# A change to a kernel

A Trainium2 kernel in Tile for eight cores. Each change is traced through the code before it is run; then its result is given, and at the end why.

## The reference

~~~python
import numpy as np
import jax
import jax.numpy as jnp
def _softmax(x, axis=-1):
    return jax.nn.softmax(x, axis=axis)
def _gelu(x):
    return jax.nn.gelu(x, approximate=True)
def _silu(x):
    return jax.nn.silu(x)
def _sigmoid(x):
    return jax.nn.sigmoid(x)
def _layernorm(x, axis=-1, eps=1e-05):
    m = jnp.mean(x, axis=axis, keepdims=True)
    v = jnp.var(x, axis=axis, keepdims=True)
    return (x - m) / jnp.sqrt(v + eps)
def _scatter_add(tgt, idx, src, axis=0):
    return tgt.at[idx].add(src)
def _segment_sum(src, seg, n):
    return jax.ops.segment_sum(src, seg, n)
kernel_name = 'mk_seq_postln_d1_jaxref_r8_d7400a'
def setup_float32(seed: int=0):
    np.random.seed(seed)
    _w = jnp.asarray
    def _L0_attn_setup():
        import jax, jax.numpy as jnp
        import numpy as np
        B, N, D, H = (8, 128, 128, 16)
        HD = D // H
        SCALE = HD ** (-0.5)
        key = jax.random.key(0)
        k1, k2, k3, k4, k5 = jax.random.split(key, 5)
        return {'x': jax.random.normal(k1, (B, N, D), dtype=jnp.float32), 'qkv_w': jax.random.normal(k2, (3 * D, D), dtype=jnp.float32) * 0.02, 'qkv_b': jax.random.normal(k3, (3 * D,), dtype=jnp.float32) * 0.02, 'fc_w': jax.random.normal(k4, (D, D), dtype=jnp.float32) * 0.02, 'fc_b': jax.random.normal(k5, (D,), dtype=jnp.float32) * 0.02}
    _L0_attn_in = _L0_attn_setup()
    def _L0_ffn_setup():
        import jax, jax.numpy as jnp
        import numpy as np
        D_IN, D_HID = (128, 512)
        def _ternary(key, shape):
            return jax.random.randint(key, shape, -1, 2).astype(jnp.float32)
        def _tlin(x, w, s):
            return jnp.einsum('bsi,oi->bso', x, w) * s
        key = jax.random.key(0)
        ks = jax.random.split(key, 12)
        inv = lambda fan: 1.0 / np.sqrt(fan).astype(np.float32)
        return {'x': jax.random.normal(ks[0], (4, 256, D_IN), dtype=jnp.float32), 'w1_w': _ternary(ks[1], (D_HID, D_IN)), 'w1_s': jax.random.uniform(ks[2], (D_HID,), dtype=jnp.float32) * inv(D_IN), 'w2_w': _ternary(ks[3], (D_HID, D_IN)), 'w2_s': jax.random.uniform(ks[4], (D_HID,), dtype=jnp.float32) * inv(D_IN), 'h1_w': _ternary(ks[5], (D_HID, D_HID)), 'h1_s': jax.random.uniform(ks[6], (D_HID,), dtype=jnp.float32) * inv(D_HID), 'h2_w': _ternary(ks[7], (D_HID, D_HID)), 'h2_s': jax.random.uniform(ks[8], (D_HID,), dtype=jnp.float32) * inv(D_HID), 'w3_w': _ternary(ks[9], (D_IN, D_HID)), 'w3_s': jax.random.uniform(ks[10], (D_IN,), dtype=jnp.float32) * inv(D_HID)}
    _L0_ffn_in = _L0_ffn_setup()
    _d = {'L0_attn_x': _L0_attn_in['x'], 'L0_attn_qkv_w': _L0_attn_in['qkv_w'], 'L0_attn_qkv_b': _L0_attn_in['qkv_b'], 'L0_attn_fc_w': _L0_attn_in['fc_w'], 'L0_attn_fc_b': _L0_attn_in['fc_b'], 'L0_ffn_w1_w': _L0_ffn_in['w1_w'], 'L0_ffn_w1_s': _L0_ffn_in['w1_s'], 'L0_ffn_w2_w': _L0_ffn_in['w2_w'], 'L0_ffn_w2_s': _L0_ffn_in['w2_s'], 'L0_ffn_h1_w': _L0_ffn_in['h1_w'], 'L0_ffn_h1_s': _L0_ffn_in['h1_s'], 'L0_ffn_h2_w': _L0_ffn_in['h2_w'], 'L0_ffn_h2_s': _L0_ffn_in['h2_s'], 'L0_ffn_w3_w': _L0_ffn_in['w3_w'], 'L0_ffn_w3_s': _L0_ffn_in['w3_s']}
    _x0 = _d['L0_attn_x']
    _d['L0_attn_x'] = jax.random.normal(jax.random.fold_in(jax.random.key(0), 1), (4, 512, 128), dtype=_x0.dtype)
    del _x0
    return _d
def reference_float32(L0_attn_x, L0_attn_qkv_w, L0_attn_qkv_b, L0_attn_fc_w, L0_attn_fc_b, L0_ffn_w1_w, L0_ffn_w1_s, L0_ffn_w2_w, L0_ffn_w2_s, L0_ffn_h1_w, L0_ffn_h1_s, L0_ffn_h2_w, L0_ffn_h2_s, L0_ffn_w3_w, L0_ffn_w3_s):
    def _L0_attn_ref(x, qkv_w, qkv_b, fc_w, fc_b):
        import jax, jax.numpy as jnp
        import numpy as np
        B, N, D, H = (8, 128, 128, 16)
        HD = D // H
        SCALE = HD ** (-0.5)
        b, n, d = x.shape
        qkv = (jnp.einsum('bnd,ed->bne', x, qkv_w) + qkv_b).reshape(b, n, H, 3 * HD)
        q, k, v = jnp.split(qkv, 3, axis=-1)
        q = q.transpose(0, 2, 1, 3)
        k = k.transpose(0, 2, 1, 3)
        v = v.transpose(0, 2, 1, 3)
        attn = jax.nn.softmax(jnp.einsum('bhqd,bhkd->bhqk', q, k) * SCALE, axis=-1)
        out = jnp.einsum('bhqk,bhkd->bhqd', attn, v)
        out = out.transpose(0, 2, 1, 3).reshape(b, n, d)
        return jnp.einsum('bnd,ed->bne', out, fc_w) + fc_b + x
    def _L0_ffn_ref(x, w1_w, w1_s, w2_w, w2_s, h1_w, h1_s, h2_w, h2_s, w3_w, w3_s):
        import jax, jax.numpy as jnp
        import numpy as np
        D_IN, D_HID = (128, 512)
        def _ternary(key, shape):
            return jax.random.randint(key, shape, -1, 2).astype(jnp.float32)
        def _tlin(x, w, s):
            return jnp.einsum('bsi,oi->bso', x, w) * s
        h = jax.nn.silu(_tlin(x, w1_w, w1_s)) * _tlin(x, w2_w, w2_s)
        h = jax.nn.gelu(_tlin(h, h1_w, h1_s), approximate=False)
        h = jax.nn.gelu(_tlin(h, h2_w, h2_s), approximate=False)
        return _tlin(h, w3_w, w3_s)
    x = L0_attn_x
    x = _layernorm(x + _L0_attn_ref(x, L0_attn_qkv_w, L0_attn_qkv_b, L0_attn_fc_w, L0_attn_fc_b), axis=-1)
    x = _layernorm(x + _L0_ffn_ref(x, L0_ffn_w1_w, L0_ffn_w1_s, L0_ffn_w2_w, L0_ffn_w2_s, L0_ffn_h1_w, L0_ffn_h1_s, L0_ffn_h2_w, L0_ffn_h2_s, L0_ffn_w3_w, L0_ffn_w3_s), axis=-1)
    return x
_drawn_inputs = setup_float32
def setup_float32(seed=0):
    import zlib
    import numpy as np
    out = dict(_drawn_inputs(seed))
    spreads = {}
    factors = {'L0_attn_qkv_w': 8.0,
     'L0_attn_qkv_b': 8.0,
     'L0_attn_fc_w': 8.0,
     'L0_attn_fc_b': 5.495,
     'L0_ffn_w1_w': 8.0,
     'L0_ffn_w1_s': 8.0,
     'L0_ffn_w2_w': 8.0,
     'L0_ffn_w2_s': 8.0,
     'L0_ffn_h1_w': 8.0,
     'L0_ffn_h1_s': 8.0,
     'L0_ffn_h2_w': 8.0,
     'L0_ffn_h2_s': 8.0,
     'L0_ffn_w3_w': 8.0,
     'L0_ffn_w3_s': 8.0}
    for name, (base, spread) in spreads.items():
        noise = np.random.default_rng([zlib.crc32(name.encode()), seed]).standard_normal(out[name].shape)
        drawn = base * np.exp(spread * noise) if base else spread * noise
        out[name] = jnp.asarray(drawn.astype(out[name].dtype))
    for name, factor in factors.items():
        out[name] = (out[name] * factor).astype(out[name].dtype)
    return out
def setup_inputs():
    return {k: jnp.asarray(v).astype(jnp.bfloat16) for k, v in setup_float32(0).items()}
def reference(**inputs):
    out = reference_float32(**{k: v.astype(jnp.float32) for k, v in inputs.items()})
    return jax.tree.map(lambda v: v.astype(jnp.bfloat16), out)
~~~

## The kernel

This version passes the check below.

~~~python
import contextlib
import math
import concourse.bass as bass
import concourse.tile as tile
from concourse import mybir
from concourse.libnrt import ArmIdentity
from concourse.kernels.custom_comms.operand import get_peer_info
AF = mybir.ActivationFunctionType
OP = mybir.AluOpType
AX = mybir.AxisListType
ENG = mybir.EngineType
F32 = mybir.dt.float32
BF = mybir.dt.bfloat16
SCALE = 8 ** -0.5
EPS = 1e-5
SHIFT = 70.0 / SCALE
ARMS = 128
GROW = 1.0234375
L_MIN = 1e-34
def input_shard_spec():
    batch = ("core_a", "core_b")
    spec = {"L0_attn_x": (batch, None, None)}
    for n in ("w1", "w2"):
        spec[f"L0_ffn_{n}_w"] = (batch, None)
        spec[f"L0_ffn_{n}_s"] = (batch,)
    for n in ("h1", "h2"):
        spec[f"L0_ffn_{n}_w"] = (batch, "hbm")
        spec[f"L0_ffn_{n}_s"] = (batch,)
    return spec
def _rank_addr(arm, r):
    want = arm.logical - arm.logical % 8 + r
    for k in range(ARMS):
        a = ArmIdentity(k, n=ARMS)
        if a.logical == want and a.pa.rid == arm.pa.rid:
            return a.pa
    raise ValueError(want)
def kernel(tc, ins, outs):
    nc = tc.nc
    out = outs[0]
    with tc.sbuf_pool(name="cst", bufs=1) as cst, tc.sbuf_pool(name="wrk", bufs=2) as wrk, \
            tc.sbuf_pool(name="pp", bufs=1) as pp, \
            tc.psum_pool(name="ps", bufs=2) as ps:
        order = {ENG.PE, ENG.Activation, ENG.DVE, ENG.Pool, ENG.SP}
        k = _Kernel(tc, nc, ins, cst, wrk, ps, pp)
        with contextlib.ExitStack() as spool:
            k.pss = spool.enter_context(tc.psum_pool(name="pss", bufs=2))
            with tc.manual_schedule(engines=order):
                k.start()
                k.front()
            with tc.manual_schedule(engines={ENG.Activation}):
                k.attend()
                spool.close()
                k.clear()
                with tc.collective(replica_groups=[list(range(8))], shared_outs=[k.every[:]], sems=1) as cc, \
                        tc.psum_pool(name="pst", bufs=4, reuse_waits="tile") as k.pst:
                    k.cc = cc
                    k.tail()
        o2 = out[:, :, :].rearrange("b (r p t) e -> p (b r) t e", r=2, p=128)
        nc.sync.dma_start(out=o2[:, 0], in_=k.mine[:])
        nc.sync.dma_start(out=o2[:, 1:8], in_=k.every[:, 1:8])
class _Kernel:
    def __init__(self, tc, nc, ins, cst, wrk, ps, pp):
        self.tc, self.nc, self.ins, self.cst, self.wrk, self.ps, self.pp = tc, nc, ins, cst, wrk, ps, pp
    def c(self, shape, name, dt=BF):
        return self.cst.tile(shape, dt, name=name)
    def ld(self, eng, shape, name, src):
        t = self.c(shape, name)
        eng.dma_start(out=t[:], in_=src)
        return t
    def start(self):
        nc, ins, g, v = self.nc, self.ins, self.nc.gpsimd, self.nc.vector
        self.hb = nc.tensor.partition_id() % 2
        x = ins["L0_attn_x"]
        self.xk = self.ld(nc.sync, [128, 2, 2, 128], "xk", x[0, :, :].rearrange("(h p t) d -> p h t d", h=2, p=128))
        self.wn = self.ld(nc.scalar, [96, 4, 128], "wn", ins["L0_attn_qkv_w"][:, :].rearrange("(c p) d -> p c d", p=96))
        nc.scalar.preload_act_table_set("natural_log_exp_and_others")
        col = lambda n: ins[n].rearrange("(p o) -> p o", p=128)
        self.brow0 = self.ld(nc.sync, [1, 384], "brow0", ins["L0_attn_qkv_b"].rearrange("(o e) -> o e", o=1))
        self.raw = self.c([128, 768], "raw")
        self.sraw = self.c([128, 4], "sraw")
        o = 0
        for i, n in enumerate(("w1", "w2", "h1", "h2")):
            w = ins[f"L0_ffn_{n}_w"]
            nc.sync.dma_start(out=self.raw[:, o:o + w.shape[1]], in_=w[:, :])
            o += w.shape[1]
        for i, n in enumerate(("w1", "w2", "h1", "h2")):
            nc.sync.dma_start(out=self.sraw[:, i:i + 1], in_=col(f"L0_ffn_{n}_s"))
        self.s3 = self.ld(nc.sync, [128, 1], "s3", col("L0_ffn_w3_s"))
        self.n3 = self.ld(nc.sync, [128, 512], "n3", ins["L0_ffn_w3_w"][:, :])
        self.vb = self.c([128, 128], "vb")
        self.fcb = self.c([128, 128], "fcb")
        vb = dict(out=self.vb[:, 0:1], in_=ins["L0_attn_qkv_b"].rearrange("(h s j) -> h j s", s=3, j=8)[:, :, 2])
        self.fcw = self.ld(nc.sync, [128, 128], "fcw", ins["L0_attn_fc_w"][:, :])
        self.zz = self.c([128, 512], "zz")
        v.memset(self.zz[:], 0.0)
        self.wTp = self.c([128, 2, 8, 32], "wTp")
        v.memset(self.wTp[:], 0.0)
        self.bpad = self.c([1, 8, 32], "bpad")
        v.memset(self.bpad[:], 0.0)
        v.memset(self.bpad[:, :, 16:18], -SHIFT)
        self.one1 = self.c([1, 128], "one1")
        v.memset(self.one1[:], 1.0)
        self.every = self.c([128, 8, 2, 128], "every")
        self.mine = self.c([128, 2, 128], "mine")
        self.x1T = self.c([128, 256], "x1T")
        self.r2 = [self.c([128, 2, 256], f"r2{i}") for i in range(2)]
        self.pt3 = [self.c([128, 1024], f"p{i}") for i in range(3)]
        self.ident = ident = self.c([128, 128], "ident")
        g.memset(ident[:], 0.0)
        hm = self.hm = self.c([128, 4, 2], "hm", F32)
        g.memset(hm[:], 1.0)
        spr = self.c([128, 4, 2], "spr", F32)
        g.memset(spr[:], 0.0)
        self.selN = self.c([128, 4, 32], "selN")
        g.memset(self.selN[:], 0.0)
        g.affine_select(out=ident[:], in_=ident[:], compare_op=OP.not_equal, fill=1.0, base=0,
                        pattern=[[-1, 128]], channel_multiplier=1)
        g.affine_select(out=hm[:], in_=hm[:], compare_op=OP.is_ge, fill=0.0, base=0,
                        pattern=[[-32, 4], [-8, 2]], channel_multiplier=1)
        g.affine_select(out=hm[:], in_=hm[:], compare_op=OP.is_ge, fill=0.0, base=7,
                        pattern=[[32, 4], [8, 2]], channel_multiplier=-1)
        g.affine_select(out=spr[:], in_=spr[:], compare_op=OP.not_equal, fill=1.0, base=-16,
                        pattern=[[-32, 4], [-1, 2]], channel_multiplier=1)
        g.tensor_scalar(self.selN[:, :, 16:18], hm[:], GROW, None, op0=OP.mult)
        self.tiny = self.c([128, 1], "tiny", F32)
        g.memset(self.tiny[:], 1e-30)
        self.eps = self.c([128, 1], "eps", F32)
        g.memset(self.eps[:], EPS)
        self.lm = self.c([128, 3], "lm", F32)
        self.lrow = self.c([128, 16, 9], "lrow")
        g.memset(self.lrow[:], 0.0)
        g.memset(self.lrow[0:1, :, 8:9], 1e-37)
        self.row01 = self.c([128, 128], "row01")
        g.memset(self.row01[:], 0.0)
        g.memset(self.row01[0:2], 1.0)
        self.nhalf = self.c([128, 1], "nhalf", F32)
        g.memset(self.nhalf[:], -0.5)
        self.vaug = self.c([128, 4, 16, 9], "vaug")
        g.memset(self.vaug[:, :, :, 8:9], 1.0)
        hs = self.c([128, 8], "hs")
        g.tensor_tensor(hs[:], hm[:].rearrange("p g j -> p (g j)"), spr[:].rearrange("p g j -> p (g j)"), op=OP.add)
        self.mk = self.c([128, 8, 128], "mk")
        g.tensor_copy(self.mk[:], hs[:].unsqueeze(2).to_broadcast([128, 8, 128]))
        self.kneg = self.c([128, 1], "kneg", F32)
        v.tensor_reduce(out=self.kneg[:], in_=spr[:].rearrange("p g j -> p (g j)"), axis=AX.X, op=OP.add, negate=True)
        for z in (self.vb, self.fcb):
            v.memset(z[:], 0.0)
        nc.sync.dma_start(**vb)
        nc.sync.dma_start(out=self.fcb[:, 0:1], in_=col("L0_attn_fc_b"))
    def dummy(self, k, n=256):
        for _ in range(k):
            self.nc.tensor.matmul(self.dm[:, 0:n], lhsT=self.zz[:, 0:128], rhs=self.zz[:, 0:n], start=True, stop=True)
    def front(self):
        nc, ps, wrk, v, a, pe = self.nc, self.ps, self.wrk, self.nc.vector, self.nc.scalar, self.nc.tensor
        ident, wTp, vaug = self.ident, self.wTp, self.vaug
        self.dmk = None
        self.sp, self.pt, self.o, self.ab, self.on, self.y, self.oT, self.x1, self.dg = {}, {}, {}, {}, {}, {}, {}, {}, {}
        self.th, self.u, self.bs, self.g, self.r1, self.h = {}, {}, {}, {}, {}, {}
        self.dm = ps.tile([128, 512], F32, name="dm", tag="o")
        pe.matmul(self.dm[:, 0:256], lhsT=self.zz[:, 0:128], rhs=self.zz[:, bass.ds(self.hb * 256, 256)], start=True, stop=True)
        self.dummy(3)
        xp = ps.tile([128, 512], BF, name="xp", tag="m")
        for i in range(4):
            pe.transpose(xp[:, i * 128:(i + 1) * 128], self.xk[:, i // 2, i % 2, :], ident[:])
        self.xT = xT = self.c([128, 576], "xT")
        v.memset(xT[:, 512:576], 0.0)
        v.tensor_copy(xT[:, 0:512], xp[:])
        a.copy(self.bpad[:, :, 0:16].rearrange("o h (a j) -> o h a j", a=2),
               self.brow0[:].rearrange("o (h a s j) -> o s h a j", a=2, s=3, j=8)[:, 0])
        wp = [ps.tile([128, 192], BF, name="wp0", tag="m"), self.pss.tile([128, 192], BF, name="wp1", tag="s")]
        for i in range(4):
            pe.transpose(wp[i // 2][:, 96 * (i % 2):96 * (i % 2) + 96], self.wn[:, i, :], ident[0:96, 0:96])
        qp0 = ps.tile([128, 258], F32, name="qp0", tag="o")
        for i in range(2):
            pe.matmul(qp0[:, 256 + i:257 + i], lhsT=self.bpad[:, 4 * i:4 * i + 4].rearrange("o g r -> o (g r)"),
                      rhs=self.one1[:, 0:1], start=True, stop=True)
        wpv = [w[:].rearrange("d (h a s j) -> d s h a j", a=2, s=3, j=8) for w in wp]
        wto = lambda q, i: wTp[:, q, 4 * i:4 * i + 4, 0:16].rearrange("d h (a j) -> d h a j", a=2)
        v.tensor_copy(wto(1, 0), wpv[0][:, 1])
        a.copy(wto(0, 0), wpv[0][:, 0])
        v.tensor_copy(wto(1, 1), wpv[1][:, 1])
        v.tensor_copy(wto(0, 1), wpv[1][:, 0])
        bcol = self.bcol = self.c([128, 2], "bcol", F32)
        v.tensor_copy(bcol[:], qp0[:, 256:258])
        wTv = self.c([128, 128], "wTv")
        for i in range(2):
            a.copy(wTv[:, 64 * i:64 * i + 64].rearrange("d (h j) -> d h j", j=8),
                   wp[i][:].rearrange("d (h s j) -> d s h j", s=3, j=8)[:, 2])
        kT = self.kT = [self.c([128, 512], f"kT{i}") for i in range(2)]
        qm = self.qm = [[self.c([128, 2, 4, 128], f"qm{i}{t}") for t in range(2)] for i in range(2)]
        selN = self.selN[:].rearrange("p g r -> p (g r)")
        def projk(i, dst):
            pe.matmul(dst, lhsT=wTp[:, 1, 4 * i:4 * i + 4].rearrange("d g r -> d (g r)"), rhs=xT[:, 0:512], start=True, stop=True)
        def projq(i, dst):
            pe.matmul(dst, lhsT=wTp[:, 0, 4 * i:4 * i + 4].rearrange("d g r -> d (g r)"),
                      rhs=xT[:, bass.ds(self.hb * 256, 256)], start=True, stop=True)
        def qfin(i, t, src, ct):
            xq = wrk.tile([128, 128], BF, name=f"xq{i}{t}", tag="xq")
            if i == 0:
                v.scalar_tensor_tensor(out=xq[:], in0=src, scalar=bcol[:, 0:1], in1=ct, op0=OP.add, op1=OP.add)
            else:
                v.tensor_tensor(xq[:], src, ct, op=OP.add)
            for hq in range(2):
                v.tensor_tensor(qm[i][t][:, hq], xq[:].unsqueeze(1).to_broadcast([128, 4, 128]),
                                self.mk[:, 4 * hq:4 * hq + 4], op=OP.mult)
        qsq = [self.c([128, 256], f"qsq{i}") for i in range(2)]
        ksq = [self.c([128, 512], f"ksq{i}") for i in range(2)]
        k2 = [self.c([128, 1], f"k2{i}", F32) for i in range(2)]
        kp = self.pss.tile([128, 2, 512], F32, name="kp", tag="s")
        projk(0, kp[:, 0])
        projq(0, qp0[:, 0:256])
        vp = self.pss.tile([128, 2, 512], F32, name="vp", tag="s")
        projk(1, vp[:, 1])
        kn = ps.tile([128, 512], F32, name="kn0", tag="m")
        for w in (slice(0, 256), slice(256, 512)):
            a.activation(ksq[0][:, w], kp[:, 0, w], AF.Square)
            pe.matmul(kn[:, w], lhsT=selN, rhs=ksq[0][:, w], start=True, stop=True)
        a.activation(qsq[0][:], qp0[:, 0:256], AF.Square, bias=bcol[:, 0:1])
        a.activation(kT[0][:], kp[:, 0], AF.Identity, bias=self.kneg[:])
        qn0 = ps.tile([128, 256], F32, name="qn0", tag="m")
        pe.matmul(qn0[:], lhsT=selN, rhs=qsq[0][:], start=True, stop=True)
        v.tensor_reduce(out=k2[0][:], in_=kn[:], axis=AX.X, op=OP.max)
        v.tensor_scalar(kT[1][:], vp[:, 1], self.kneg[:], None, op0=OP.add)
        qp1 = ps.tile([128, 256], F32, name="qp1", tag="m")
        projq(1, qp1[:])
        self.dummy(2)
        for kt in range(4):
            pe.matmul(vp[:, 0, kt * 128:(kt + 1) * 128], lhsT=xT[:, kt * 128:(kt + 1) * 128], rhs=wTv[:], start=True, stop=True)
        lq = [self.c([128, 128], f"lq{t}", F32) for t in range(2)]
        ct = [self.c([128, 128], f"ct{t}") for t in range(2)]
        for t in range(2):
            a.activation(lq[t][:], qn0[:, 128 * t:128 * t + 128], AF.Ln, bias=self.tiny[:], scale=k2[0][:])
            a.activation(ct[t][:], lq[t][:], AF.Exp, scale=0.5)
        a.copy(vaug[:, :, :, 0:8], vp[:, 0].rearrange("p (k h j) -> p k h j", k=4, j=8))
        a.activation(ksq[1][:], kT[1][:], AF.Square)
        self.consts2()
        self.dummy(2)
        self.wprep()
        qfin(0, 0, qp0[:, 0:128], ct[0][:])
        self.S(0)
        self.S(1)
        self.oinit(0)
        self.wevac()
        qs1 = self.c([128, 256], "qs1", F32)
        v.tensor_scalar(qs1[:], qp1[:], bcol[:, 1:2], None, op0=OP.add)
        v.tensor_tensor(qsq[1][:], qs1[:], qs1[:], op=OP.mult)
        kn1 = ps.tile([128, 512], F32, name="kn1", tag="m")
        pe.matmul(kn1[:], lhsT=selN, rhs=ksq[1][:], start=True, stop=True)
        qn1 = ps.tile([128, 256], F32, name="qn1", tag="m")
        pe.matmul(qn1[:], lhsT=selN, rhs=qsq[1][:], start=True, stop=True)
        v.tensor_reduce(out=k2[1][:], in_=kn1[:], axis=AX.X, op=OP.max)
        qk1 = self.c([128, 256], "qk1", F32)
        v.tensor_scalar(qk1[:], qn1[:], k2[1][:], 1e-30, op0=OP.mult, op1=OP.add)
        qfin(0, 1, qp0[:, 128:256], ct[1][:])
        self.share()
        self.attend = lambda: self._attend(locals_)
        locals_ = dict(qfin=qfin, qk1=qk1, qs1=qs1)
    def _attend(self, d):
        ps, v, a, pe = self.ps, self.nc.vector, self.nc.scalar, self.nc.tensor
        qfin, qk1, qs1 = (d[n] for n in "qfin qk1 qs1".split())
        ct1 = self.c([128, 256], "ct1")
        def guard_s1():
            a.activation(qk1[:], qk1[:], AF.Ln)
            a.activation(ct1[:], qk1[:], AF.Exp, scale=0.5)
        def qfin1(t):
            return lambda: qfin(1, t, qs1[:, 128 * t:128 * t + 128], ct1[:, 128 * t:128 * t + 128])
        acts = {2: guard_s1}
        def bias():
            self.bprep()
            qfin1(1)()
            self.bevac()
        def ys():
            self.yalloc()
            self.ypre()
        fill = {
            1: [self.fcprep], 2: [bias], 3: [qfin1(0), self.w3prep], 6: [ys],
            7: [lambda: self.norm(1), lambda: self.low(1)], 8: [lambda: self.onT(1)],
            9: [lambda: self.fc(1), lambda: self.stats(1)], 10: [lambda: self.diag(1, self.rs)],
            11: [lambda: self.norm(0), lambda: self.x1t(1), lambda: self.low(0)],
            12: [lambda: self.keep(1)], 14: [lambda: self.keep(2), lambda: self.x1t(0)],
        }
        pre = {12: [lambda: self.onT(0)]}
        first = {11: [lambda: self.AV(11)], 13: [lambda: self.fc(0), lambda: self.ln1(0)]}
        with self.tc.manual_schedule(engines={ENG.PE, ENG.Activation, ENG.DVE, ENG.Pool}):
            for n in range(16):
                self.EX(n)
                if n in acts:
                    acts[n]()
                for f in first.get(n, []):
                    f()
                if n + 2 < 16:
                    self.S(n + 2)
                for f in pre.get(n, []):
                    f()
                if n < 15 and n != 11:
                    self.AV(n)
                for f in fill.get(n, []):
                    f()
    def tail(self):
        nc = self.nc
        nc.scalar.preload_act_table_set("gelu_and_others")
        with self.tc.manual_schedule(engines={ENG.PE, ENG.Activation, ENG.DVE, ENG.Pool}):
            self._tail()
        self.redo()
        self.send()
    def _tail(self):
        A, B = 0, 1
        nc = self.nc
        self.AV(15)
        self.norm(2)
        self.low(2)
        self.la(A)
        self.lb(A)
        self.tp[2] = self.dmk[:, 448:512]
        nc.vector.tensor_copy(self.bs[A][:, 0:1], self.part(A, 0, self.ab[A][1]))
        self.onT(2)
        self.fc(2)
        self.tanh(A, 0), self.prod1(A, 0), self.tanh(A, 2), self.prod1(A, 2)
        self.side(A, 2), self.side(A, 3)
        self.prod2(A, 0), self.prod2(A, 2)
        self.tanh(A, 1)
        self.stats(2)
        self.tanh(A, 3), self.side(A, 1)
        self.ycopy(2)
        self.diag(2, self.rs)
        self.prod1(A, 1), self.prod1(A, 3), self.prod2(A, 1), self.prod2(A, 3)
        self.keep(1)
        for k in 0, 2, 1:
            self.hl(A, "h1", (k,))
        self.x1t(2, evac=False)
        nc.scalar.copy(self.x1T[:, self.col[2]], self.xtp[2])
        self.hl(A, "h1", (3,))
        self.flag()
        self.la(B), self.lb(B)
        self.gelu(A, "h1", (0, 1))
        self.tanh(B, 0), self.tanh(B, 1)
        self.gelu(A, "h1", (2, 4))
        self.prod1(B, 0), self.prod1(B, 1), self.prod2(B, 0), self.prod2(B, 1)
        for k in 0, 1, 2:
            self.hl(A, "h2", (k,))
        self.flag2()
        self.hl(B, "h1", (0, 1)), self.hl(B, "h1", (2, 3))
        self.gelu(B, "h1")
        self.hl(A, "h2", (3,))
        self.hl(B, "h2", (0, 1)), self.hl(B, "h2", (2, 3))
        self.gelu(A, "h2"), self.gelu(B, "h2")
        self.count()
        f = [self.fin(0), self.fin(1)]
        self.ln2(f)
    def clear(self):
        e = self.every[:].rearrange("p r t d -> p (r t d)")
        self.nc.gpsimd.tensor_scalar(e[:, 0:512], self.allw[:, 7, 0:512], 0.0, None, op0=OP.mult)
        for w in range(1, 4):
            self.nc.gpsimd.tensor_copy(e[:, 512 * w:512 * w + 512], e[:, 0:512])
    def flag(self):
        nc, wrk = self.nc, self.wrk
        lm = wrk.tile([128, 1], F32, name="lmin", tag="lmin")
        nc.vector.tensor_reduce(out=lm[:], in_=self.lm[:], axis=AX.X, op=OP.min)
        self.ok = wrk.tile([128, 1], BF, name="ok", tag="ok")
        nc.vector.tensor_scalar(self.ok[:], lm[:], L_MIN, None, op0=OP.is_ge)
    def flag2(self):
        nc = self.nc
        nc.tensor.matmul(self.cp, lhsT=self.ones[:], rhs=self.ok[:], start=True, stop=True)
        self.cnt = self.wrk.tile([1, 1], mybir.dt.int32, name="cnt", tag="cnt")
        nc.vector.tensor_copy(self.cnt[:], self.cp[0:1])
    def count(self):
        engines = [ENG.PE, ENG.Activation, ENG.DVE, ENG.Pool]
        self.good = self.nc.values_load(self.cnt[0:1, 0:1], engines=engines, min_val=0, max_val=128)
    def redo(self):
        tc, nc, wrk = self.tc, self.nc, self.wrk
        mine2 = self.c([128, 2, 128], "mine2")
        with tc.If(self.good < 128):
            for t in range(3):
                self.exact(t)
                self.norm(t, paired=False)
            self.yalloc()
            self.ypre()
            for t in range(3):
                self.onT(t, paired=False)
                self.fc(t)
                self.lnx(t, self.y[t], "a")
                self.diag(t, self.rx, 1.0)
                x1 = wrk.tile([128, 128], BF, name=f"xx1{t}", tag="ys")
                nc.vector.tensor_copy(x1[:], self.y[t][:, 0:128])
                self.x1[t] = x1[:]
                self.x1t(t)
            for t in range(2):
                self.la(t), self.lb(t)
                for fn in self.tanh, self.side, self.prod1, self.prod2:
                    for i in range(len(self.parts[t])):
                        if t == 0 or fn != self.side:
                            fn(t, i)
                for name in "h1", "h2":
                    self.hl(t, name, (0, 1)), self.hl(t, name, (2, 3))
                    self.gelu(t, name)
            for t in range(2):
                f = self.fin(t)
                self.lnx(t, f, "b")
                nc.vector.tensor_scalar(mine2[:, t], f[:, 0:128], self.rx[:], None, op0=OP.mult)
            nc.gpsimd.tensor_copy(self.mine[:], mine2[:])
    def lnx(self, t, y, nm):
        nc, wrk = self.nc, self.wrk
        j2 = wrk.tile([128, 130], BF, name=f"xj{nm}{t}", tag="j2")
        y = y[:, 0:min(130, y.shape[1])]
        self.rx = wrk.tile([128, 1], F32, name=f"rx{nm}{t}", tag="rs")
        nc.scalar.activation(j2[:, 0:y.shape[1]], y, AF.Square, scale=128 ** -0.5, accum_out=self.rx[:])
        nc.scalar.activation(self.rx[:], self.rx[:], AF.Ln)
        nc.scalar.activation(self.rx[:], self.rx[:], AF.Exp, scale=-0.5)
    def exact(self, t):
        nc, wrk, pe, v = self.nc, self.wrk, self.nc.tensor, self.nc.vector
        o = self.ps.tile([128, 512], F32, name=f"xo{t}", tag="o")
        ov = self.o[t] = o[:, 0:144].rearrange("p (h j) -> p h j", j=9)
        for st in range(2):
            qp = self.ps.tile([128, 128], F32, name=f"xqp{t}{st}", tag="m")
            pe.matmul(qp[:], lhsT=self.wTp[:, 0, 4 * st:4 * st + 4].rearrange("d g r -> d (g r)"),
                      rhs=self.xT[:, bass.ds(self.hb * 256 + self.off[t], 128)], start=True, stop=True)
            qs = wrk.tile([128, 128], BF, name=f"xqs{t}{st}", tag="xqs")
            v.tensor_scalar(qs[:], qp[:], self.bcol[:, st:st + 1], SCALE, op0=OP.add, op1=OP.mult)
            qh = wrk.tile([128, 8, 128], BF, name=f"xqh{t}{st}", tag="xqh")
            v.tensor_tensor(qh[:], qs[:].unsqueeze(1).to_broadcast([128, 8, 128]),
                            self.hm[:].rearrange("p g j -> p (g j)").unsqueeze(2).to_broadcast([128, 8, 128]), op=OP.mult)
            for i in range(0, 8, 2):
                nm = wrk.tile([128, 2], F32, name=f"xm{t}{st}{i}", tag="xm")
                p = wrk.tile([128, 2, 512], BF, name=f"xp{t}{st}{i}", tag="xp")
                tp = self.pst.tile([128, 2, 4, 128], BF, name=f"xt{t}{st}{i}", tag="t")
                pT = wrk.tile([128, 2, 4, 128], BF, name=f"xpT{t}{st}{i}", tag="xpT")
                for j in range(2):
                    s = self.pst.tile([128, 512], F32, name=f"xs{t}{st}{i}{j}", tag="t")
                    pe.matmul(s[:], lhsT=qh[:, i + j], rhs=self.kT[st][:], start=True, stop=True)
                    v.tensor_reduce(out=nm[:, j:j + 1], in_=s[:], axis=AX.X, op=OP.max, negate=True)
                    nc.scalar.activation(p[:, j], s[:], AF.Exp, bias=nm[:, j:j + 1])
                    for k in range(4):
                        pe.transpose(tp[:, j, k], p[:, j, 128 * k:128 * k + 128], self.ident[:])
                v.tensor_copy(pT[:], tp[:])
                for j in range(2):
                    h = 8 * st + i + j
                    for k in range(4):
                        pe.matmul(ov[:, h], lhsT=pT[:, j, k], rhs=self.vaug[:, k, h], start=(k == 0 and h == 0),
                                  stop=(k == 3), skip_group_check=True)
    @staticmethod
    def bf(val):
        m, e = math.frexp(val)
        return math.ldexp(round(m * 256) / 256, e)
    def consts2(self):
        g, s = self.nc.gpsimd, self
        s.cen = s.c([128, 128], "cen")
        g.tensor_scalar(s.cen[:], s.ident[:], 1.0 / 128, None, op0=OP.subtract)
        s.cen2 = s.c([128, 130], "cen2")
        g.memset(s.cen2[:, 128:130], 0.0)
        g.tensor_scalar(s.cen2[:, 0:128], s.cen[:], 2.0, None, op0=OP.mult)
        s.wt = {}
        f = s.c([128, 4], "sf", F32)
        g.tensor_copy(f[:], s.sraw[:])
        s.ws = s.c([128, 768], "ws")
        for i, (lo, hi) in enumerate(((0, 128), (128, 256), (256, 512), (512, 768))):
            g.tensor_scalar(s.ws[:, lo:hi], s.raw[:, lo:hi], f[:, i:i + 1], 0.5 if i == 1 else 1.0, op0=OP.mult, op1=OP.mult)
        f3 = s.c([128, 1], "sf3", F32)
        g.tensor_copy(f3[:], s.s3[:])
        s.w3s = s.c([128, 512], "ws3")
        g.tensor_scalar(s.w3s[:], s.n3[:], f3[:], None, op0=OP.mult)
        s.brow = s.c([128, 130], "brow")
        g.memset(s.brow[:, 128:130], 0.0)
        for c, val in ((128, (64 * EPS) ** 0.5), (129, -(64 * EPS) ** 0.5)):
            hi = s.bf(val)
            g.memset(s.brow[0:2, c:c + 1], val - hi)
            g.memset(s.brow[0:1, c:c + 1], hi)
        s.ones = s.c([128, 128], "ones")
        g.memset(s.ones[:], 1.0)
        s.dup = s.c([128, 64], "dup")
        g.tensor_tensor(s.dup[:], s.ident[:, 0:64], s.ident[:, 64:128], op=OP.add)
        s.onz = [s.c([128, 16, 8], f"onz{i}") for i in range(2)]
        s.oTz = [s.c([128, 128], f"oTz{i}") for i in range(2)]
        for z in s.onz + s.oTz:
            g.memset(z[:], 0.0)
    def wprep(self):
        nc = self.nc
        p = self.ps.tile([128, 5, 128], BF, name="pw", tag="m")
        nc.tensor.transpose(p[:, 0], self.ws[:, bass.ds(self.hb * 128, 128)], self.ident[:])
        for i in range(4):
            nc.tensor.transpose(p[:, 1 + i], self.ws[:, 256 + 128 * i:384 + 128 * i], self.ident[:])
        self.myw = self.c([128, 640], "myw")
        self.pw = p
    def wevac(self):
        self.nc.vector.tensor_copy(self.myw[:], self.pw[:].rearrange("p i f -> p (i f)"))
    def share(self):
        tc = self.tc
        self.allw = self.c([128, 8, 640], "allw")
        with tc.collective(replica_groups=[list(range(8))], shared_outs=[self.allw[:]], sems=1) as cc:
            cc.remote_dma_broadcast_einops(self.allw[:], self.myw[:], remote_sem=cc.sems[0], repeat="R p f -> S p R f")
            cc.wait_inc(cc.sems[0], 16, acquire=[self.allw[:]])
    def w12(self, i, c):
        return self.allw[:, 2 * c + i, 0:128]
    def wh(self, name, k, c):
        o = (128 if name == "h1" else 384) + 128 * (k % 2)
        return self.allw[:, 2 * c + k // 2, o:o + 128]
    off = (0, 128, 192)
    col = (slice(0, 128), slice(128, 192), slice(192, 256))
    batch = (slice(0, 192), slice(192, 256))
    chunks = [(t, st, h, k) for t, st, hs in ((0, 0, 2), (1, 0, 1), (1, 1, 1), (0, 1, 2), (2, 0, 1), (2, 1, 1))
              for h in range(hs) for k in (0, 1)]
    def S(self, n):
        t, st, hq, kp = self.chunks[n]
        sp = self.sp[n] = self.pss.tile([128, 1024], F32, name=f"s{n}", tag="s")
        qm = self.qm[st]
        for kk in range(2):
            k0 = (2 * kp + kk) * 128
            dst = sp[:, 512 * kk:512 * kk + 512]
            if t == 0:
                rhs = qm[0][:, hq]
                dst = dst.rearrange("p (h q) -> p h q", h=4)
            else:
                o = self.off[t] - 128
                rhs = qm[1][:].rearrange("p a g q -> p (a g) q")[:, :, o:o + 64]
                dst = dst.rearrange("p (h q) -> p h q", h=8)
            self.nc.tensor.matmul(dst, lhsT=self.kT[st][:, k0:k0 + 128], rhs=rhs, start=True, stop=True)
    def EX(self, n):
        self.pt[n] = self.pt3[n % 3]
        self.nc.scalar.activation(self.pt[n][:], self.sp[n][:], AF.Exp, scale=SCALE)
    def oinit(self, t):
        n = 2 if t else 1
        o = self.ps.tile([128, 512], F32, name=f"o{t}", tag="o")[:, 0:144 * n]
        self.nc.tensor.matmul(o.rearrange("p (t h j) -> p t h j", t=n, j=9), lhsT=self.row01[:],
                              rhs=self.lrow[:].unsqueeze(1).to_broadcast([128, n, 16, 9]), start=True, stop=False, skip_group_check=True)
        for i in range(n):
            self.o[t + i] = o[:, 144 * i:144 * i + 144].rearrange("p (h j) -> p h j", j=9)
    def keep(self, k):
        if self.dmk is None:
            self.dmk = self.ps.tile([128, 512], F32, name="dmk", tag="o")
        for _ in range(k):
            self.nc.tensor.matmul(self.dmk[:, 0:448], lhsT=self.zz[:, 0:128], rhs=self.zz[:, 0:448], start=True, stop=True)
    def AV(self, n):
        t, st, hq, kp = self.chunks[n]
        if t not in self.o:
            self.oinit(t)
        ov = self.o[t]
        step = 2 if t else 1
        for kk in range(2):
            for i in range(4):
                h = 8 * st + 4 * hq + step * i
                kt = 2 * kp + kk
                q0 = 512 * kk + 128 * i
                self.nc.tensor.matmul(ov[:, h:h + step], lhsT=self.pt[n][:, q0:q0 + 128], rhs=self.vaug[:, kt, h:h + step],
                                      start=False, stop=(kt == 3), skip_group_check=True)
    def fcprep(self):
        nc, ps = self.nc, self.ps
        fp = ps.tile([128, 128], F32, name="fp", tag="m")
        nc.tensor.matmul(fp[:], lhsT=self.fcw[:], rhs=self.cen[:], start=True, stop=True)
        fcT = self.wt["fc"] = self.c([128, 128], "fcT")
        nc.vector.tensor_copy(fcT[:], fp[:])
    def bprep(self):
        nc, ps = self.nc, self.ps
        bp = ps.tile([128, 128], F32, name="bp", tag="m")
        nc.tensor.matmul(bp[:], lhsT=self.vb[:], rhs=self.wt["fc"][:], start=True, stop=False)
        nc.tensor.matmul(bp[:], lhsT=self.fcb[:], rhs=self.cen[:], start=False, stop=True)
        self.bp = bp
    def bevac(self):
        self.nc.vector.tensor_copy(self.brow[:, 0:128], self.bp[:])
    def w3prep(self):
        nc = self.nc
        p = self.ps.tile([128, 4, 128], F32, name="p3", tag="m")
        w3 = self.w3s
        for k in range(4):
            nc.tensor.matmul(p[:, k], lhsT=w3[:, 128 * k:128 * k + 128], rhs=self.cen[:], start=True, stop=True)
        w = self.wt["3"] = self.c([128, 4, 128], "T3")
        nc.vector.tensor_copy(w[:], p[:])
    def norm(self, t, paired=True):
        nc, wrk = self.nc, self.wrk
        ov = self.o[t]
        rc = wrk.tile([128, 16, 1], F32, name=f"rc{t}", tag="rc")
        nc.vector.reciprocal(rc[:], ov[:, :, 8:9])
        if t and paired:
            on = self.on[t] = self.onz[t - 1]
            for i in range(2):
                r = slice(64 * i, 64 * i + 64)
                nc.vector.tensor_tensor(on[r, i::2], ov[r, i::2, 0:8], rc[r, i::2].to_broadcast([64, 8, 8]), op=OP.mult)
        else:
            on = self.on[t] = wrk.tile([128, 16, 8], BF, name=f"on{t}", tag=f"on{t}")
            nc.vector.tensor_tensor(on[:], ov[:, :, 0:8], rc[:].to_broadcast([128, 16, 8]), op=OP.mult)
    def low(self, t):
        ov = self.o[t]
        self.nc.vector.tensor_reduce(out=self.lm[:, t:t + 1], in_=ov[:, :, 8], axis=AX.X, op=OP.min)
    def yalloc(self):
        yb = self.yb = self.ps.tile([128, 512], F32, name="y", tag="m")
        self.y = {t: yb[:, 130 * t:130 * t + 130] for t in range(3)}
        sc = self.ps.tile([128, 512], F32, name="scr", tag="m")
        self.cp = sc[:, 0:1]
        self.tp = {0: sc[:, 0:128], 1: sc[:, 256:320], 2: sc[:, 384:448]}
        self.xtp = {0: sc[:, 128:256], 1: sc[:, 320:384], 2: sc[:, 448:512]}
    def ypre(self):
        mm = self.nc.tensor.matmul
        yb = self.yb[:, 0:390].rearrange("p (t e) -> p t e", t=3)
        mm(yb, lhsT=self.row01[:], rhs=self.brow[:].unsqueeze(1).to_broadcast([128, 3, 130]), start=True, stop=False,
           skip_group_check=True)
        for t in range(3):
            mm(self.y[t], lhsT=self.xT[:, bass.ds(self.hb * 256 + self.off[t], 128)], rhs=self.cen2[:],
               start=False, stop=False, skip_group_check=True)
    def onT(self, t, paired=True, evac=True):
        nc, wrk, tp = self.nc, self.wrk, self.tp[t]
        on = self.on[t][:].rearrange("p h j -> p (h j)")
        oT = self.oT[t] = self.oTz[t - 1] if t else wrk.tile([128, 128], BF, name=f"oT{t}", tag="oT")
        w = 64 if t else 128
        nc.tensor.matmul(tp, lhsT=on, rhs=self.dup[:] if t and paired else self.ident[:, 0:w], start=True, stop=True)
        self.oTe = lambda: nc.vector.tensor_copy(oT[:, 0:w], tp)
        if evac:
            self.oTe()
    def fc(self, t):
        self.nc.tensor.matmul(self.y[t][:, 0:128], lhsT=self.oT[t][:], rhs=self.wt["fc"][:], start=False, stop=True, skip_group_check=True)
    def rstd(self, t, y, nm):
        wrk = self.wrk
        ss = wrk.tile([128, 1], F32, name=f"ss{nm}{t}", tag="ss")
        self.square(y, ss[:])
        return self.pow(t, ss[:], nm)
    def ycopy(self, t):
        ys = self.wrk.tile([128, 128], BF, name=f"ys{t}", tag="ys")
        self.nc.scalar.copy(ys[:], self.y[t][:, 0:128])
        self.x1[t] = ys[:]
    def pow(self, t, ss, nm):
        rs = self.wrk.tile([128, 1], F32, name=f"rs{nm}{t}", tag="rs")
        self.nc.gpsimd.tensor_tensor(rs[:], ss, self.nhalf[:], op=OP.pow)
        return rs
    def diag(self, t, rs, gain=(128 / 130) ** 0.5):
        dg = self.dg[t] = self.wrk.tile([128, 128], BF, name=f"dg{t}", tag="dg")
        if t < 2:
            self.nc.vector.tensor_scalar(dg[:], self.ident[:], rs[:], gain, op0=OP.mult, op1=OP.mult)
        else:
            self.nc.gpsimd.tensor_scalar(dg[:, 0:64], self.ident[:, 0:64], rs[:], None, op0=OP.mult)
    def stats(self, t):
        nc, wrk = self.nc, self.wrk
        if t < 2:
            st = wrk.tile([128, 6], F32, name=f"st{t}", tag="st")
            nc.vector.bn_stats(st[:], self.y[t])
            mv = wrk.tile([128, 2], F32, name=f"mv{t}", tag="mv")
            nc.vector.bn_aggr(mv[:], st[:])
            self.rs = self.pow(t, mv[:, 1:2], "a")
            ys = wrk.tile([128, 128], BF, name=f"ys{t}", tag="ys")
            nc.vector.tensor_copy(ys[:], self.y[t][:, 0:128])
            self.x1[t] = ys[:]
        else:
            self.rs = self.rstd(t, self.y[t], "a")
    def ln1(self, t):
        self.stats(t)
        self.diag(t, self.rs)
    def x1t(self, t, evac=True):
        nc, tp, w = self.nc, self.xtp[t], 64 if t else 128
        nc.tensor.matmul(tp, lhsT=self.x1[t], rhs=self.dg[t][:, 0:w], start=True, stop=True)
        if evac:
            self.x1e(t)
    def x1e(self, t):
        self.nc.vector.tensor_copy(self.x1T[:, self.col[t]], self.xtp[t])
    parts = ([(k, k + 1) for k in range(4)], [(0, 2), (2, 4)])
    def la(self, t):
        w = self.batch[t].stop - self.batch[t].start
        if t == 0:
            a = [self.pst.tile([128, 2, w], F32, name=f"a{t}{hf}", tag="t") for hf in range(2)]
            b = [self.pst.tile([128, 2, w], F32, name=f"b{t}{hf}", tag="t") for hf in range(2)]
            b = [x[:] for x in b]
        else:
            a = [self.pst.tile([128, 2, w], F32, name=f"a{t}{hf}", tag="t") for hf in range(2)]
            b = self.ps.tile([128, 4, w], F32, name=f"b{t}", tag="m")
            b = [b[:, 0:2], b[:, 2:4]]
        self.ab[t] = a, b, w
        new = lambda n, dt: self.wrk.tile([128, 4, w], dt, name=f"{n}{t}", tag=f"{n}{t}")
        self.th[t] = new("th", F32)
        self.u[t], self.bs[t], self.g[t], self.r1[t] = (new(n, BF) for n in ("u", "bs", "g", "r1"))
        self.l12(t, 0, a)
    def lb(self, t):
        self.l12(t, 1, self.ab[t][1])
    def l12(self, t, i, dst):
        for k in range(4):
            self.nc.tensor.matmul(dst[k // 2][:, k % 2], lhsT=self.w12(i, k), rhs=self.x1T[:, self.batch[t]], start=True, stop=True)
    def part(self, t, i, p=None):
        lo, hi = self.parts[t][i]
        if p is None:
            return slice(lo, hi)
        return p[lo // 2][:, lo % 2:lo % 2 + hi - lo]
    def tanh(self, t, i):
        self.nc.scalar.activation(self.th[t][:, self.part(t, i)], self.part(t, i, self.ab[t][0]), AF.Tanh, scale=0.5)
    def side(self, t, i):
        self.nc.scalar.copy(self.bs[t][:, self.part(t, i)], self.part(t, i, self.ab[t][1]))
    def prod1(self, t, i):
        s = self.part(t, i)
        self.nc.vector.scalar_tensor_tensor(out=self.u[t][:, s], in0=self.th[t][:, s], scalar=1.0, in1=self.part(t, i, self.ab[t][0]),
                                            op0=OP.add, op1=OP.mult)
    def prod2(self, t, i):
        s = self.part(t, i)
        b = self.bs[t][:, s] if t == 0 else self.part(t, i, self.ab[t][1])
        self.nc.vector.tensor_tensor(self.g[t][:, s], self.u[t][:, s], b, op=OP.mult)
    def hl(self, t, name, ks):
        if 0 in ks:
            w = self.batch[t].stop - self.batch[t].start
            pools = ((self.ps, "o"),) * 2 if (t, name) == (0, "h1") else ((self.pst, "t"),) * 2
            self.h[t, name] = [p.tile([128, 2, w], F32, name=f"h{name}{t}{hf}", tag=g) for hf, (p, g) in enumerate(pools)]
        src = self.g[t] if name == "h1" else self.r1[t]
        for hf in range(2):
            for k in ks:
                for c in range(2):
                    self.nc.tensor.matmul(self.h[t, name][hf][:, c], lhsT=self.wh(name, k, 2 * hf + c), rhs=src[:, k],
                                          start=(k == 0 and c == 0), stop=(k == 3), skip_group_check=True)
    def gelu(self, t, name, cuts=(0, 2, 4)):
        spans = [(0, 1), (1, 2)] if cuts == (0, 1) else list(zip(cuts, cuts[1:]))
        for lo, hi in spans:
            dst = self.r1[t][:, lo:hi] if name == "h1" else self.r2[lo // 2][:, lo % 2:lo % 2 + hi - lo, self.batch[t]]
            self.nc.scalar.activation(dst, self.h[t, name][lo // 2][:, lo % 2:lo % 2 + hi - lo], AF.Gelu)
    def fin(self, t):
        nc = self.nc
        tok = slice(128 * t, 128 * t + 128)
        f = self.ps.tile([128, 129], F32, name=f"f{t}", tag="o")
        nc.vector.memset(f[:, 128:129], (128 * EPS) ** 0.5)
        nc.tensor.matmul(f[:, 0:128], lhsT=self.x1T[:, tok], rhs=self.cen[:], start=True, stop=False)
        for k in range(4):
            nc.tensor.matmul(f[:, 0:128], lhsT=self.r2[k // 2][:, k % 2, tok], rhs=self.wt["3"][:, k], start=False, stop=(k == 3))
        return f
    def ln2(self, f):
        nc, wrk = self.nc, self.wrk
        ss = wrk.tile([128, 2], F32, name="ssb", tag="ssb")
        rs = wrk.tile([128, 2], F32, name="rsb", tag="rsb")
        for t in range(2):
            self.square(f[t][:], ss[:, t:t + 1])
        nc.gpsimd.tensor_tensor(rs[:], ss[:], self.nhalf[:].to_broadcast([128, 2]), op=OP.pow)
        nc.vector.tensor_scalar(self.mine[:, 0], f[0][:, 0:128], rs[:, 0:1], None, op0=OP.mult)
        nc.scalar.activation(self.mine[:, 1], f[1][:, 0:128], AF.Copy, scale=rs[:, 1:2])
    def square(self, y, ss):
        j = self.wrk.tile([128, 130], BF, name="jsq", tag="j2")
        self.nc.scalar.activation(j[:, 0:y.shape[1]], y, AF.Square, scale=128 ** -0.5, accum_out=ss)
    def send(self):
        tc, cc, every, mine = self.tc, self.cc, self.every, self.mine
        for arm in tc.SwitchCoreId([ENG.Pool], n=ARMS):
            r = arm.logical % 8
            if r != 0:
                pi = get_peer_info(arm.pa, _rank_addr(arm, 0))
                cc.remote_dma(every[:, r], mine[:], remote_sem=cc.sems[0], pid=pi.peer_pid,
                              routing_id=pi.peer_routing_id, dma_engine_mask=pi.peer_dma_mask)
            else:
                tot = sum(bin(get_peer_info(_rank_addr(arm, k), arm.pa).peer_dma_mask).count("1") for k in range(1, 8))
                cc.wait_entry_barrier(synchronizes=[every[:]])
                cc.wait_inc(cc.sems[0], tot, acquire=[every[:]])
~~~

## The check

Each version is built for the chip and then run in the instruction-level simulator with its race detector on. The run must end, and the outputs must be finite and agree with the reference within bounds. A version can fail by a data race, a semaphore race, a deadlock, NaN or inf, wrong values, a read of memory that it has not written, or a refusal by the build. The simulator fills memory that was never written with NaN and refuses most reads of bytes that still belong to an earlier tile. Tile gives a tile its slot at its first write; tiles of one tag take their slots in the order in which the code first writes them, while other ready work may be reordered; a deadlock over slots is found when the kernel is built.

## Change 1, to the kernel above

~~~diff
--- before.py
+++ after.py
@@ -279,17 +279,15 @@
             11: [lambda: self.norm(0), lambda: self.x1t(1), lambda: self.low(0)],
             12: [lambda: self.keep(1)], 14: [lambda: self.keep(2), lambda: self.x1t(0)],
         }
-        pre = {12: [lambda: self.onT(0)]}
-        first = {11: [lambda: self.AV(11)], 13: [lambda: self.fc(0), lambda: self.ln1(0)]}
+        pre = {12: [lambda: self.onT(0)], 13: [lambda: self.ln1(0)]}
+        mid = {13: lambda: self.fc(0)}
         with self.tc.manual_schedule(engines={ENG.PE, ENG.Activation, ENG.DVE, ENG.Pool}):
             for n in range(16):
                 self.EX(n)
                 if n in acts:
                     acts[n]()
-                for f in first.get(n, []):
-                    f()
                 if n + 2 < 16:
-                    self.S(n + 2)
+                    self.S(n + 2, mid.get(n))
                 for f in pre.get(n, []):
                     f()
                 if n < 15 and n != 11:
@@ -309,11 +307,12 @@
         self.AV(15)
         self.norm(2)
         self.low(2)
-        self.la(A)
-        self.lb(A)
+        self.la(A, early=(0, 1))
         self.tp[2] = self.dmk[:, 448:512]
         nc.vector.tensor_copy(self.bs[A][:, 0:1], self.part(A, 0, self.ab[A][1]))
+        self.lb(A, (2,))
         self.onT(2)
+        self.lb(A, (3,))
         self.fc(2)
         self.tanh(A, 0), self.prod1(A, 0), self.tanh(A, 2), self.prod1(A, 2)
         self.side(A, 2), self.side(A, 3)
@@ -498,12 +497,14 @@
     batch = (slice(0, 192), slice(192, 256))
     chunks = [(t, st, h, k) for t, st, hs in ((0, 0, 2), (1, 0, 1), (1, 1, 1), (0, 1, 2), (2, 0, 1), (2, 1, 1))
               for h in range(hs) for k in (0, 1)]
-    def S(self, n):
+    def S(self, n, mid=None):
         t, st, hq, kp = self.chunks[n]
         sp = self.sp[n] = self.pss.tile([128, 1024], F32, name=f"s{n}", tag="s")
         qm = self.qm[st]
         for kk in range(2):
             k0 = (2 * kp + kk) * 128
+            if kk == 1 and mid:
+                mid()
             dst = sp[:, 512 * kk:512 * kk + 512]
             if t == 0:
                 rhs = qm[0][:, hq]
@@ -563,19 +564,21 @@
             nc.tensor.matmul(p[:, k], lhsT=w3[:, 128 * k:128 * k + 128], rhs=self.cen[:], start=True, stop=True)
         w = self.wt["3"] = self.c([128, 4, 128], "T3")
         nc.vector.tensor_copy(w[:], p[:])
-    def norm(self, t, paired=True):
+    def norm(self, t, paired=True, cut=(0, 16)):
         nc, wrk = self.nc, self.wrk
         ov = self.o[t]
-        rc = wrk.tile([128, 16, 1], F32, name=f"rc{t}", tag="rc")
-        nc.vector.reciprocal(rc[:], ov[:, :, 8:9])
+        lo, hi = cut
+        rc = wrk.tile([128, 16, 1], F32, name=f"rc{t}{lo}", tag="rc")
+        nc.vector.reciprocal(rc[:, lo:hi], ov[:, lo:hi, 8:9])
         if t and paired:
             on = self.on[t] = self.onz[t - 1]
             for i in range(2):
                 r = slice(64 * i, 64 * i + 64)
                 nc.vector.tensor_tensor(on[r, i::2], ov[r, i::2, 0:8], rc[r, i::2].to_broadcast([64, 8, 8]), op=OP.mult)
         else:
-            on = self.on[t] = wrk.tile([128, 16, 8], BF, name=f"on{t}", tag=f"on{t}")
-            nc.vector.tensor_tensor(on[:], ov[:, :, 0:8], rc[:].to_broadcast([128, 16, 8]), op=OP.mult)
+            if lo == 0:
+                self.on[t] = wrk.tile([128, 16, 8], BF, name=f"on{t}", tag=f"on{t}")
+            nc.vector.tensor_tensor(self.on[t][:, lo:hi], ov[:, lo:hi, 0:8], rc[:, lo:hi].to_broadcast([128, hi - lo, 8]), op=OP.mult)
     def low(self, t):
         ov = self.o[t]
         self.nc.vector.tensor_reduce(out=self.lm[:, t:t + 1], in_=ov[:, :, 8], axis=AX.X, op=OP.min)
@@ -648,7 +651,7 @@
     def x1e(self, t):
         self.nc.vector.tensor_copy(self.x1T[:, self.col[t]], self.xtp[t])
     parts = ([(k, k + 1) for k in range(4)], [(0, 2), (2, 4)])
-    def la(self, t):
+    def la(self, t, early=()):
         w = self.batch[t].stop - self.batch[t].start
         if t == 0:
             a = [self.pst.tile([128, 2, w], F32, name=f"a{t}{hf}", tag="t") for hf in range(2)]
@@ -662,11 +665,12 @@
         new = lambda n, dt: self.wrk.tile([128, 4, w], dt, name=f"{n}{t}", tag=f"{n}{t}")
         self.th[t] = new("th", F32)
         self.u[t], self.bs[t], self.g[t], self.r1[t] = (new(n, BF) for n in ("u", "bs", "g", "r1"))
+        self.l12(t, 1, b, early)
         self.l12(t, 0, a)
-    def lb(self, t):
-        self.l12(t, 1, self.ab[t][1])
-    def l12(self, t, i, dst):
-        for k in range(4):
+    def lb(self, t, ks=range(4)):
+        self.l12(t, 1, self.ab[t][1], ks)
+    def l12(self, t, i, dst, ks=range(4)):
+        for k in ks:
             self.nc.tensor.matmul(dst[k // 2][:, k % 2], lhsT=self.w12(i, k), rhs=self.x1T[:, self.batch[t]], start=True, stop=True)
     def part(self, t, i, p=None):
         lo, hi = self.parts[t][i]
~~~

### Trace

1. The hunks, in order.
- `_attend`: `first` is removed, with its `AV(11)` at n=11 and `fc(0)`, `ln1(0)` at n=13. `ln1(0)` moves to `pre[13]`, and `fc(0)` is passed to `S(15)` as `mid`. Touches the o0 accumulator, the y bank (tag "m") and s15 (pss, tag "s").
- `_tail`: `la(A, early=(0, 1))`, then `lb(A, (2,))` before `onT(2)` and `lb(A, (3,))` after it. Touches the four pst banks of tag "t" and dmk (tag "o").
- `S`: an optional call between its two matmuls.
- `norm`: a `cut` argument with default (0, 16), and rc renamed.
- `la`, `lb`, `l12`: selectable k, with the early half of b issued before a.

2. `S(n + 2, mid.get(n))` at n=13 means `S(15)`. The PE order becomes: first matmul of s15 into `sp[:, 0:512]`, then `fc(0)`, then the second matmul into `sp[:, 512:1024]`. Could this wait in a circle? s15 needs the slot of s13, whose reader `EX(13)` comes earlier in the same iteration. `fc(0)` needs oT0, copied out by `onT(0)` in `pre[12]`, and `wt["fc"]` from n=1. Nothing it waits for lies later in the code. The two halves of s15 are 2 KiB each, so separate banks with `start=True`. `fc(0)` targets the y bank, so it disturbs neither.

3. `ln1(0)` in `pre[13]` runs after `S(15, mid)` returns, so `bn_stats` of `self.y[0]` still follows `fc(0)`. Its diag dg0 is read by `x1t(0)` in `fill[14]`. `self.rs` is set and consumed within `ln1`, so no other token block picks it up. This move closes.

4. Which call now issues `AV(11)`? Chunks by number: 0-3 are (0,0,·), 4-5 are (1,0,·), 6-7 are (1,1,·), 8-11 are (0,1,·), 12-13 are (2,0,·), 14-15 are (2,1,·). So chunk 11 is (t=0, st=1, hq=1, kp=1). The general call is still guarded by `if n < 15 and n != 11:`. The removed line was `first = {11: [lambda: self.AV(11)], ...}`. The new `pre` has keys 12 and 13, the new `mid` has key 13, `fill[11]` is `norm(0)`, `x1t(1)`, `low(0)`, and the tail calls only `AV(15)`. No remaining line calls `AV(11)`.

5. What is lost, by hand. For n=10, kp=0: kt = 0, 1 and h = 8 + 4 + i = 12..15. For n=11 it would be kt = 2, 3 with the same heads. `ov[:, 12:16]` therefore holds the sums over keys of kt 0 and 1 only, columns 0-7 and the denominator column 8 alike. S(11) and EX(11) still run, but pt[11] is not read. Heads 0-11 of t=0 are complete: chunks 0-3 give heads 0-7 and chunks 8-9 give heads 8-11.

6. Does the loss show first as something other than values? `oinit(0)` wrote all 144 columns with `start=True`, so each read column was written. The four heads never get `stop=True`, which only `kt == 3` gives; the Trainium skill, "PSUM — Partial Sum Buffer", states that `last_mm` has no observable effect, and these matmuls carry `skip_group_check=True`. Column 8 of each head is at least the 1e-37 seed plus positive exponentials, so the reciprocal stays finite for any ordinary sum. EX(14) rewrites `pt3[2]` after EX(11), and both this overwrite and the read in `AV(8)` are ordinary tracked dependencies. No race comes from the omission.

7. Could the guarded recomputation hide it? `redo` acts only if `self.good < 128`, from `lm >= L_MIN` with L_MIN = 1e-34. Exponents are score minus a norm bound plus 70. With weights of std about 0.16 over 128 inputs, q and k entries have std near 1.8 and eight-entry norms near 5, maxima perhaps 10. The bound is then about 35 after SCALE, so typical exponents stay far above ln(1e-34) = -78. Summing over 256 keys rather than 512 barely moves the minimum. The flag should stay good and `mine` is not replaced.

8. Size of the error. In four of sixteen heads the softmax of 128 of the core's 256 tokens is taken over half the keys and renormalised. Score std is near 3, so the weights are peaked and often the dominant key is among those dropped. The head output then changes by about the spread of v, near 1.8. Through fc weights of std 0.16 over 32 inputs this is roughly 1 per element, against a pre-norm spread of 2 to 3. The layernorm does not remove it and the FFN follows it. That is well beyond bf16 rounding.

9. Tail, `la(A, early=(0, 1))`. `l12(t, 1, b, early)` writes `b[0][:, 0]` and `b[0][:, 1]`, then a in full. First writes become b00, a00, a01, and b01 at `lb(A, (2,))`. Four tiles, four bufs, no predecessor in pst: slots suffice. Each is 2 × 192 × 4 = 1536 bytes, within one bank. The DVE copy of `part(A, 0, b)` reads b[0][:, 0], already written, while `lb(A, (2,))` and `(3,)` write b[1], another bank.

10. The second `start=True` in b[1] (k=3) clears bits and not the finished k=2 data, as that PSUM page says. `side(A, 2)` and `side(A, 3)` come after both. Does `la(B)` obtain slots? `prod1(A, ·)` and all the sides of A precede it in code, so every reader of those banks can finish. In `redo`, early is `()` and `lb` uses `range(4)`: all k are covered.

11. `norm` with the default cut gives lo=0, hi=16: the same slices, `on` allocated because `lo == 0`, and the `[128, 16, 8]` broadcast unchanged. No caller passes `cut`. For the paired path rc is wholly written before `rc[r, i::2]` is read. Closed.

12. Weighing. The reordered fc, ln1 and first-layer matmuls hold on slots, banks and dependencies. The dropped `AV(11)` occurs on every schedule and every core, leaves finite memory, and is not likely to be rescued by the exact branch. The forecast is a run that ends with finite outputs differing from the reference.

Verdict before the run: it gives wrong values (chance of passing: 3 in 100).

### Result

The version gave wrong values.

~~~text
AssertionError: relative error 2.431685e-01 > 2e-2
assert 0.2431685273821903 < 0.02
~~~

## Trying a fix

Step 4 found it: no line calls `AV(11)`, so heads 12 to 15 keep half their keys (step 5), which yields the relative error 0.243 against 2e-2. The guard `n != 11` outlived the removed `first`; dropping it issues `AV(11)` after `S(13)` and before `norm(0)`.

~~~diff
--- before.py
+++ after.py
@@ -291,5 +291,5 @@
                 for f in pre.get(n, []):
                     f()
-                if n < 15 and n != 11:
+                if n < 15:
                     self.AV(n)
                 for f in fill.get(n, []):
~~~

Each of chunks 0 to 14 is now added once in the loop and chunk 15 in `_tail`. `AV(11)` needs only `EX(11)` and o0, and `norm(0)` and `low(0)` in `fill[11]` come after it. `S(13)` needs the slot of s11, released by `EX(11)`, so no circle forms. No tile is added. The remaining risk is a second fault in the moved `fc(0)` or the early half of b, hidden by the wrong values; the trace's steps 2, 9 and 10 hold for both. Chance of passing: 93 in 100.

The patched version passed the check.

The pass confirms that the missing `AV(11)` was the whole fault in the simulator; the version was not run on a chip. The patch cures it, adds no extra ordering and keeps every hunk. "`AV(11)` needs only `EX(11)` and o0" is too narrow: it also reads `vaug`, written in `front`. The hunks passed together, so none is proven alone, and no caller uses a `cut` other than the default.

## Why change 1 failed

The deciding rule comes from the code: every pair of head and key tile must be accumulated once before `norm` reads its block. Before the change, the guard `n != 11` was safe because the entry for 11 in `first` made the call that the guard skipped. A chip would be harmed too (not run), because the matmuls are absent from the program.

The trace in hindsight. Step 4 decided it by listing the remaining callers and finding none for `AV(11)`; step 5 gave the right heads and key tiles, and both hold.

The first result confirms that the output stays finite and wrong. Step 6 had argued that it stays finite; steps 7 and 8 had argued from estimated magnitudes that it is wrong and not replaced by `redo`, and no run prints those magnitudes. The patched version's pass supports, for the simulator, steps 2, 3, 9 and 10: `fc(0)` inside `S(15)`, the moved `ln1(0)` and the early `b` matmuls. For step 11 it covers the default `cut` alone. The trace named no second fault, and none showed.

To carry over. When a change to an unrolled schedule removes a table of special-case calls, check each exclusion in the general path that relied on it, and count that every chunk is still accumulated exactly once.
